# A change to a kernel

A Trainium2 kernel in raw Bass. Each change is traced through the code before it is run; then its result is given, and at the end why.

## The inputs

The reference program's inputs, by name, type and shape:

~~~text
x: float32 [6250, 128]
src: int32 [100000]
dst: int32 [100000]
edge_weight: float32 [100000]
L0_gnn_Wm1: float32 [256, 256]
L0_gnn_bm1: float32 [256]
L0_gnn_Wm2: float32 [256, 256]
L0_gnn_bm2: float32 [256]
L0_gnn_Wm3: float32 [256, 128]
L0_gnn_bm3: float32 [128]
L0_gnn_Wn1: float32 [256, 256]
L0_gnn_bn1: float32 [256]
L0_gnn_Wn2: float32 [256, 128]
L0_gnn_bn2: float32 [128]
L1_gnn_Wm: float32 [257, 128]
L1_gnn_bm: float32 [128]
L1_gnn_W1: float32 [256, 128]
L1_gnn_b1: float32 [128]
L1_gnn_W2: float32 [128, 128]
L1_gnn_b2: float32 [128]
~~~

## The kernel

This version passes the check below. Parts that the changes do not touch are left out, as marked.

~~~python
from contextlib import ExitStack
import numpy as np
import concourse.bass as bass
from concourse import mybir
from concourse.alu_op_type import AluOpType as ALU
F32 = mybir.dt.float32
BF16 = mybir.dt.bfloat16
I32 = mybir.dt.int32
ACT = mybir.ActivationFunctionType
N, E, D, H = 6250, 100000, 128, 256
P = 128
T = 512
G = T // P
U = 4
IT = -(-E // (T * U))
TILES = IT * U
EP = TILES * T
ROWS = EP // P
NB = -(-N // P)
NB += NB % 2
NP = NB * P
FAR = float(NP)
RESTART = -3.0e38
EPS = 1e-5
def at_least(eng, sem, value):
    if isinstance(value, int) and value <= 0:
        return
    eng.wait_ge(sem, value)
def over(eng, body, count):
    body(0)
    with eng.Fori(1, count - 1) as i:
        body(i)
    body(count - 1)
def staged(eng, body, stages):
    lead = (stages + 3) // 2
    pairs = (NB + stages - 1 + 1) // 2
# ... lines 37 to 51 left out
def rows(t, i, n=P):
    return t[n * i:n * i + n, :] if isinstance(i, int) else t[bass.ds(i * n, n), :]
def program(nc, d):
    ctx = ExitStack()
    with ctx:
        def sb(name, shape, dt=F32):
            return ctx.enter_context(nc.sbuf_tensor(name, shape, dt))
        def sem(name):
            return ctx.enter_context(nc.semaphore(name))
        def dram(name, shape, dt=F32):
            return nc.dram_tensor(name, shape, dt, kind="Internal").ap()
        a_t, b_t = dram("a_t", (NP, H)), dram("b_t", (NP, H))
        keep_t, pen_t = dram("keep_t", (EP,), BF16), dram("pen_t", (EP,), BF16)
        sum_t = dram("sum_t", (EP, H))
        z_t, p_t = dram("z_t", (NP, D)), dram("p_t", (NP, D))
        max_t = dram("max_t", (EP, D))
        diag = sb("diag", [P, 2 * P])
        ident = diag[:, 1:P + 1]
        below = diag[:, 0:P]
        wrap = diag[:, P:2 * P]
        wm1 = sb("wm1", [P, 2 * H])
        wm2 = sb("wm2", [P, 2, H])
        wm3 = sb("wm3", [P, 2, D])
        wn1 = sb("wn1", [P, 2, H])
        wn2 = sb("wn2", [P, 2, D])
        wd_s = sb("wd_s", [P, 2, D])
        ww = sb("ww", [1, D])
        w1 = sb("w1", [P, 2, D])
        w2 = sb("w2", [P, D])
# ... lines 81 to 88 left out
        eps = sb("eps", [P, 1])
        node = sb("node", [P, NB])
        node_i = sb("node_i", [P, NB], I32)
        src = sb("src", [P, ROWS], I32)
        dst = sb("dst", [P, ROWS], I32)
        cnt = sb("cnt", [P, NB + 1])
        tiles_le = sb("tiles_le", [P, NB])
# ... lines 96 to 100 left out
        s_turn, s_aggr = sem("pool_turn"), sem("dve_aggr")
        bank = [ctx.enter_context(nc.psum_tensor(f"bank{i}", [P, 512], F32)) for i in range(8)]
        with ExitStack() as sx:
            def tmp(name, shape, dt=F32):
                return sx.enter_context(nc.sbuf_tensor(name, shape, dt))
            W = EP // P
# ... lines 107 to 115 left out
            s_cast, s_coarse, s_idx = sem("s_cast"), sem("s_coarse"), sem("s_idx")
            s_row = [sem("s_row0"), sem("s_row1")]
            s_rowf, s_hit, s_cnt, s_deg_ps, s_deg = sem("s_rowf"), sem("s_hit"), sem("s_cnt"), sem("s_deg_ps"), sem("s_deg")
            s_zero = sem("s_zero")
            block = sx.enter_context(nc.Block())
            @block.sync
            def _(sp):
                sp.dma_start(cur_i[:, :], d["dst_cur"].rearrange("(p c) -> p c", p=P)).then_inc(s_edges, 16)
                sp.dma_start(prev_i[:, :], d["dst_prev"].rearrange("(p c) -> p c", p=P)).then_inc(s_edges, 16)
                sp.dma_start(last_i[:, :], d["dst_last"].partition_broadcast(P)).then_inc(s_edges, 16)
                sp.dma_start(src[:, :], d["src"]).then_inc(s_edges, 16)
                sp.dma_start(dst[:, :], d["dst"]).then_inc(s_edges, 16)
                halves = {"L0_gnn_Wm1": wm1.rearrange("p (a n) -> p a n", a=2), "L0_gnn_Wm2": wm2, "L0_gnn_Wm3": wm3,
                          "L0_gnn_Wn1": wn1, "L0_gnn_Wn2": wn2, "L1_gnn_W1": w1}
                for name, t in halves.items():
                    sp.dma_start(t[:, :, :], d[name].rearrange("(a p) n -> p a n", p=P)).then_inc(s_w, 16)
                sp.dma_start(wd_s[:, :, :], d["L1_gnn_Wm"][0:2 * D, :].rearrange("(a p) n -> p a n", p=P)).then_inc(s_w, 16)
                sp.dma_start(ww[:, :], d["L1_gnn_Wm"][2 * D:2 * D + 1, :]).then_inc(s_w, 16)
                sp.dma_start(w2[:, :], d["L1_gnn_W2"]).then_inc(s_w, 16)
                sp.dma_start(ab_bias[:, H:2 * H], d["L0_gnn_bm1"].partition_broadcast(P)).then_inc(s_w, 16)
                for name, t in {"L0_gnn_bm3": bm3, "L0_gnn_bn2": bn2, "L1_gnn_bm": bm, "L1_gnn_b2": b2}.items():
                    sp.dma_start(t[:, :], d[name].partition_broadcast(P)).then_inc(s_w, 16)
                for name, t in {"L0_gnn_bm2": bm2, "L0_gnn_bn1": bn1, "L1_gnn_b1": b1}.items():
                    sp.dma_start(t[:, :], d[name]).then_inc(s_w, 16)
                sp.wait_ge(s_mask, 2)
                sp.dma_start(keep_t.rearrange("(p c) -> p c", p=P), keep[:, :]).then_inc(s_mask_st, 16)
                sp.dma_start(pen_t.rearrange("(p c) -> p c", p=P), pen[:, :]).then_inc(s_mask_st, 16)
                sp.wait_ge(s_mask_st, 32)
                sp.wait_ge(s_edges, 5 * 16)
                sp.wait_ge(s_w, 17 * 16)
            @block.gpsimd
            def _(pool):
                pool.memset(diag[:, :], 0.0).then_inc(s_diag, 1)
                pool.wait_ge(s_diag, 1)
                pool.affine_select(out=diag[:, :], in_=diag[:, :], compare_op=ALU.not_equal, fill=1.0, base=1,
                                   pattern=[[-1, 2 * P]], channel_multiplier=1).then_inc(s_diag, 1)
                pool.iota(node_i[:, :], pattern=[[P, NB]], base=0, channel_multiplier=1).then_inc(s_iota, 1)
                def fetch_row(b, q):
                    pool.wait_ge(s_idx, b + 1)
                    pool.sem_inc(s_turn, 1)
                    pool.indirect_dma_start(row_i[:, q, :], None, d["dst_rows"],
                                            bass.IndirectOffsetOnAxis(ap=idx[:, q:q + 1], axis=0)).then_inc(s_row[q], 16)
                staged(pool, lambda k, u, live: fetch_row(k, u), 1)
            @block.vector
            def _(dve):
# ... lines 161 to 165 left out
                dve.tensor_copy(prev[:, :], prev_i[:, :])
                dve.tensor_copy(last[:, :], last_i[:, :])
                dve.wait_ge(s_iota, 1)
                dve.tensor_copy(node[:, :], node_i[:, :]).then_inc(s_cast, 1)
                dve.wait_ge(s_cast, 1)
                dve.tensor_tensor(keep[:, :], cur[:, :], prev[:, :], ALU.is_equal).then_inc(s_mask, 1)
                dve.wait_ge(s_mask, 1)
                dve.tensor_scalar(pen[:, :], keep[:, :], -RESTART, RESTART, ALU.mult, ALU.add).then_inc(s_mask, 1)
                def count(k, u, live):
                    if live[2]:
                        b = k - 2
                        dve.wait_ge(s_row[u], (k - u) * 8 if not isinstance(k, int) else 16 * (k // 2))
                        at_least(dve, s_hit, b)
                        dve.tensor_copy(row_f[:, :], row_i[:, u, :]).then_inc(s_rowf, 1)
# ... lines 180 to 203 left out
            def _(pe):
                pe.wait_ge(s_diag, 2)
                pe.wait_ge(s_cnt, 1)
                pe.wait_ge(s_zero, 1)
                pe.matmul(bank[0][:, 0:NB], below, cnt[:, 1:NB + 1], start=True, stop=False)
                pe.matmul(bank[0][:, 0:NB], wrap, cnt[:, 0:NB], start=False, stop=True).then_inc(s_deg_ps, 1)
        with ExitStack() as sx:
            def tmp(name, shape, dt=F32):
                return sx.enter_context(nc.sbuf_tensor(name, shape, dt))
            xb, xt, ab = tmp("xb", [P, 2, D]), tmp("xt", [P, 2, P]), tmp("ab", [P, 2, 2 * H])
            s_x = [sem("s_x0"), sem("s_x1")]
            s_st = [sem("s_ab0"), sem("s_ab1")]
            s_xt_ps, s_xt, s_ab_ps, s_ab = sem("s_xt_ps"), sem("s_xt"), sem("s_ab_ps"), sem("s_ab")
            block = sx.enter_context(nc.Block())
            @block.sync
            def _(sp):
                def step(k, u, live):
                    if live[0]:
                        block_rows = rows(d["x"], k)
                        at_least(sp, s_xt_ps, k - 1)
                        sp.dma_start(xb[:, u, :], block_rows).then_inc(s_x[u], 16)
                    if live[3]:
                        b, q = k - 3, (u + 1) % 2
                        ra, rb = rows(a_t, b), rows(b_t, b)
                        sp.wait_ge(s_ab, b + 1)
                        sp.dma_start(ra, ab[:, q, 0:H]).then_inc(s_st[q], 16)
                        sp.dma_start(rb, ab[:, q, H:2 * H]).then_inc(s_st[q], 16)
                staged(sp, step, 4)
                for q in range(2):
                    sp.wait_ge(s_st[q], NB // 2 * 32)
            @block.tensor
            def _(pe):
                def step(k, u, live):
                    if live[1]:
                        b, q = k - 1, (u + 1) % 2
                        pe.wait_ge(s_x[q], 16 * ((b - q) // 2 + 1) if isinstance(b, int) else 8 * (b - q) + 16)
                        at_least(pe, s_xt, b - 1)
                        pe.transpose(bank[q][:, 0:P], xb[:, q, :], ident).then_inc(s_xt_ps, 1)
                    if live[2]:
                        b, q = k - 2, u
                        pe.wait_ge(s_xt, b + 1)
                        at_least(pe, s_ab, b - 1)
                        pe.matmul(bank[2 + q][:, :], xt[:, q, :], wm1[:, :], start=True, stop=True).then_inc(s_ab_ps, 1)
                staged(pe, step, 3)
            @block.scalar
            def _(act):
                def step(k, u, live):
                    if live[0]:
                        act.wait_ge(s_xt_ps, k + 1)
                        at_least(act, s_ab_ps, k - 1)
                        act.copy(xt[:, u, :], bank[u][:, 0:P]).then_inc(s_xt, 1)
                staged(act, step, 1)
            @block.vector
            def _(dve):
                def step(k, u, live):
                    if live[0]:
                        dve.wait_ge(s_ab_ps, k + 1)
                        at_least(dve, s_st[u], 32 * ((k - u) // 2) if isinstance(k, int) else 16 * (k - u))
                        dve.tensor_tensor(ab[:, u, :], bank[2 + u][:, :], ab_bias[:, :], ALU.add).then_inc(s_ab, 1)
                staged(dve, step, 1)
        with ExitStack() as sx:
            def tmp(name, shape, dt=F32):
                return sx.enter_context(nc.sbuf_tensor(name, shape, dt))
            ia, ib = tmp("ia", [P, U, G], I32), tmp("ib", [P, U, G], I32)
            ga, gb = tmp("ga", [P, U, G, H]), tmp("gb", [P, U, G, H])
            keep = tmp("keep0", [P, U, T], BF16)
            h1, h2 = tmp("h1", [P, 2, 2, T]), tmp("h2", [P, 2, 2, T])
            sc = tmp("sc", [P, 2, 2, T])
            rowed = tmp("rowed", [P, 2, G, H])
            s_idx = sem("l0_idx")
            s_g = [sem(f"l0_gather{s}") for s in range(U)]
            s_keep = [sem(f"l0_keep{s}") for s in range(U)]
            s_st = [sem(f"l0_store{s}") for s in range(2)]
            s_pre, s_h1, s_w2, s_h2 = sem("l0_pre"), sem("l0_h1"), sem("l0_w2"), sem("l0_h2")
            s_scan, s_out_ps, s_out, s_zero = sem("l0_scan"), sem("l0_out_ps"), sem("l0_out"), sem("l0_zero")
            pre, hid, back = bank[0:2], bank[2:4], bank[4:6]
            block = sx.enter_context(nc.Block())
            @block.gpsimd
            def _(pool):
                def body(i):
                    for s in range(U):
                        t = i * U + s
                        pool.wait_ge(s_idx, t + 1)
                        at_least(pool, s_pre, 2 * t - 2 * U + 2)
                        pool.sem_inc(s_turn, 1)
                        for j in range(G):
                            pool.indirect_dma_start(ga[:, s, j, :], None, a_t, bass.IndirectOffsetOnAxis(
                                ap=ia[:, s, j:j + 1], axis=0)).then_inc(s_g[s], 16)
                            pool.indirect_dma_start(gb[:, s, j, :], None, b_t, bass.IndirectOffsetOnAxis(
                                ap=ib[:, s, j:j + 1], axis=0)).then_inc(s_g[s], 16)
                over(pool, body, IT)
            @block.sync
            def _(sp):
                def masks(t, s):
                    sp.dma_start(keep[:, s, :], keep_t[bass.ds(t * T, T)].partition_broadcast(P)).then_inc(s_keep[s], 16)
                for s in range(U):
                    masks(s, s)
                def body(i):
                    for s in range(U):
                        t = i * U + s
                        out = sum_t[bass.ds(t * T, T), :].rearrange("(j p) f -> p j f", p=P)
                        sp.wait_ge(s_out, 2 * t + 2)
                        sp.dma_start(out, rowed[:, s % 2, :, :]).then_inc(s_st[s % 2], 16)
                        if not (isinstance(i, int) and i > 0):
                            nxt = keep_t[bass.ds(t * T + U * T, T)].partition_broadcast(P)
                            sp.wait_ge(s_scan, 2 * t + 2)
                            sp.dma_start(keep[:, s, :], nxt).then_inc(s_keep[s], 16)
                over(sp, body, IT)
                for q in range(2):
                    sp.wait_ge(s_st[q], TILES // 2 * 16)
            @block.tensor
            def _(pe):
                def transpose_in(t, s, first=False):
                    pe.wait_ge(s_g[s], (t - s) * 32 + 128)
                    for h in range(2):
                        at_least(pe, s_h1, 2 * t - 2 + h + 1)
                        for r in (ga, gb):
                            for j in range(G):
                                last = pe.matmul(pre[h][:, P * j:P * j + P], r[:, s, j, P * h:P * h + P], ident,
                                                 is_transpose=True, start=(r is ga and j == 0),
                                                 stop=(r is gb and j == G - 1))
                        last.then_inc(s_pre, 1)
                def layer2(t, s):
                    q = s % 2
                    pe.wait_ge(s_h1, 2 * t + 2)
                    for m in range(2):
                        at_least(pe, s_h2, 2 * t - 2 + m + 1)
                        for k in range(2):
                            last = pe.matmul(hid[m][:, :], wm2[:, k, P * m:P * m + P], h1[:, q, k, :],
                                             start=(k == 0), stop=(k == 1))
                        last.then_inc(s_w2, 1)
                def transpose_out(t, s):
                    q = s % 2
                    pe.wait_ge(s_scan, 2 * t + 2)
                    for c in range(2):
                        at_least(pe, s_out, 2 * t - 2 + c + 1)
                        for jj in range(2):
                            for h in range(2):
                                j = 2 * c + jj
                                last = pe.transpose(back[c][:, H * jj + P * h:H * jj + P * h + P],
                                                    sc[:, q, h, P * j:P * j + P], ident)
                        last.then_inc(s_out_ps, 1)
                transpose_in(0, 0)
                def body(i):
                    for s in range(U):
                        t = i * U + s
                        if not (isinstance(i, int) and i > 0 and s == U - 1):
                            transpose_in(t + 1, (s + 1) % U)
                        layer2(t, s)
                        if not (isinstance(t, int) and t == 0):
                            transpose_out(t - 1, (s - 1) % U)
                over(pe, body, IT)
                transpose_out(TILES - 1, U - 1)
            @block.scalar
            def _(act):
                def relu1(t, s):
                    at_least(act, s_w2, 2 * t - 2)
                    for h in range(2):
                        act.wait_ge(s_pre, 2 * t + h + 1)
                        act.activation(h1[:, s % 2, h, :], pre[h][:, :], ACT.Relu).then_inc(s_h1, 1)
                def relu2(t, s):
                    for m in range(2):
                        act.wait_ge(s_w2, 2 * t + m + 1)
                        at_least(act, s_scan, 2 * t - 4 + m + 1)
                        act.activation(h2[:, s % 2, m, :], hid[m][:, :], ACT.Relu, bias=bm2[:, m:m + 1]).then_inc(s_h2, 1)
                def copy_out(t, s):
                    q = s % 2
                    at_least(act, s_st[q], ((t - q) // 2 * 16) if isinstance(t, int) else (t - q) * 8)
                    for c in range(2):
                        act.wait_ge(s_out_ps, 2 * t + c + 1)
                        act.copy(rowed[:, q, 2 * c:2 * c + 2, :].rearrange("p j f -> p (j f)"), back[c][:, :]).then_inc(s_out, 1)
                relu1(0, 0)
                def body(i):
                    for s in range(U):
                        t = i * U + s
                        if not (isinstance(i, int) and i > 0 and s == U - 1):
                            relu1(t + 1, (s + 1) % U)
                        relu2(t, s)
                        if not (isinstance(t, int) and t == 0):
                            copy_out(t - 1, (s - 1) % U)
                over(act, body, IT)
                copy_out(TILES - 1, U - 1)
            @block.vector
            def _(dve):
                dve.memset(sc[:, 1, :, T - 1:T], 0.0).then_inc(s_zero, 1)
                for s in range(U):
                    dve.tensor_copy(ia[:, s, :], src[:, G * s:G * s + G])
                    dve.tensor_copy(ib[:, s, :], dst[:, G * s:G * s + G]).then_inc(s_idx, 1)
                dve.wait_ge(s_zero, 1)
                def body(i):
                    for s in range(U):
                        t, q = i * U + s, s % 2
                        dve.wait_ge(s_keep[s], i * 16 + 16)
                        at_least(dve, s_out_ps, 2 * t - 2)
                        for h in range(2):
                            dve.wait_ge(s_h2, 2 * t + h + 1)
                            at_least(dve, s_scan, 2 * t - 2 + h + 1)
                            dve.tensor_tensor_scan(sc[:, q, h, :], keep[:, s, :], h2[:, q, h, :],
                                                   sc[:, 1 - q, h, T - 1:T], ALU.mult, ALU.add).then_inc(s_scan, 1)
                        if not (isinstance(i, int) and i > 0):
                            nxt = (i * U + U + s) * G
                            dve.tensor_scalar(ia[:, s, :], src[:, bass.ds(nxt, G)], 1.0, None, ALU.mult)
                            dve.tensor_scalar(ib[:, s, :], dst[:, bass.ds(nxt, G)], 1.0, None, ALU.mult).then_inc(s_idx, 1)
                over(dve, body, IT)
        with ExitStack() as sx:
            def tmp(name, shape, dt=F32):
                return sx.enter_context(nc.sbuf_tensor(name, shape, dt))
# ... lines 411 to 431 left out
            def loads(b, q, each=16):
                return each * ((b - q) // 2 + 1) if isinstance(b, int) else (each // 2) * (b - q) + each
            block = sx.enter_context(nc.Block())
            S = 8
            @block.gpsimd
            def _(pool):
                def step(k, u, live):
                    if live[0]:
                        pool.wait_ge(s_idx, k + 1)
                        at_least(pool, s_ht_ps, k - 1)
                        pool.sem_inc(s_turn, 1)
                        pool.indirect_dma_start(hg[:, u, :], None, sum_t, bass.IndirectOffsetOnAxis(
                            ap=idx[:, u:u + 1], axis=0)).then_inc(s_g[u], 16)
                staged(pool, step, 1)
# ... lines 446 to 603 left out
        with ExitStack() as sx:
            def tmp(name, shape, dt=F32):
                return sx.enter_context(nc.sbuf_tensor(name, shape, dt))
# ... lines 607 to 621 left out
            def _(pool):
                def body(i):
                    for s in range(U):
                        t = i * U + s
                        pool.wait_ge(s_idx, t + 1)
                        at_least(pool, s_pre, t - U + 1)
                        pool.sem_inc(s_turn, 1)
                        for j in range(G):
                            pool.indirect_dma_start(gp[:, s, j, :], None, p_t, bass.IndirectOffsetOnAxis(
                                ap=ia[:, s, j:j + 1], axis=0)).then_inc(s_g[s], 16)
                over(pool, body, IT)
# ... lines 633 to 664 left out
                def transpose_out(t, s):
                    q = s % 2
                    pe.wait_ge(s_scan, t + 1)
                    at_least(pe, s_out, t - 1)
                    for j in range(G):
                        last = pe.transpose(back[q][:, P * j:P * j + P], sc[:, q, P * j:P * j + P], ident)
                    last.then_inc(s_out_ps, 1)
                def body(i):
                    for s in range(U):
                        t = i * U + s
                        message(t, s)
                        if not (isinstance(t, int) and t == 0):
                            transpose_out(t - 1, (s - 1) % U)
# ... lines 678 to 680 left out
            def _(act):
                def body(i):
                    for s in range(U):
                        t, q = i * U + s, s % 2
                        act.wait_ge(s_out_ps, t + 1)
                        at_least(act, s_st[q], ((t - q) // 2 * 16) if isinstance(t, int) else (t - q) * 8)
                        act.copy(rowed[:, q, :, :].rearrange("p j f -> p (j f)"), back[q][:, :]).then_inc(s_out, 1)
                over(act, body, IT)
# ... lines 689 to 706 left out
        with ExitStack() as sx:
            def tmp(name, shape, dt=F32):
                return sx.enter_context(nc.sbuf_tensor(name, shape, dt))
# ... lines 710 to 727 left out
            S = 7
            @block.gpsimd
            def _(pool):
                def step(k, u, live):
                    if live[0]:
                        pool.wait_ge(s_idx, k + 1)
                        at_least(pool, s_m1, k - 1)
                        pool.sem_inc(s_turn, 1)
                        pool.indirect_dma_start(mg[:, u, :], None, max_t, bass.IndirectOffsetOnAxis(
                            ap=idx[:, u:u + 1], axis=0)).then_inc(s_g[u], 16)
                staged(pool, step, 1)
# ... lines 739 to 859 left out
WEIGHTS = ["L0_gnn_Wm1", "L0_gnn_bm1", "L0_gnn_Wm2", "L0_gnn_bm2", "L0_gnn_Wm3", "L0_gnn_bm3", "L0_gnn_Wn1",
           "L0_gnn_bn1", "L0_gnn_Wn2", "L0_gnn_bn2", "L1_gnn_Wm", "L1_gnn_bm", "L1_gnn_W1", "L1_gnn_b1",
           "L1_gnn_W2", "L1_gnn_b2"]
def kernel(**inputs):
# ... lines 864 to 867 left out
    def padded(a, size, fill):
        out = _np.full((size,) + a.shape[1:], fill, a.dtype)
        out[:a.shape[0]] = a
        return out
    def by_partition(a):
        return _np.ascontiguousarray(padded(a, EP, 0).reshape(ROWS, P).T)
    src, dst = _np.asarray(inputs["src"]), _np.asarray(inputs["dst"])
    dst_cur = padded(dst, EP, NP)
    dst_prev = _np.full((EP,), -1, dst.dtype)
    dst_prev[1:] = dst_cur[:-1]
    arrays = {
# ... lines 879 to 882 left out
        "dst_prev": dst_prev,
        "dst_last": _np.ascontiguousarray(dst_cur[P - 1::P]),
        "dst_rows": dst_cur.reshape(ROWS, P),
        "edge_weight": padded(_np.asarray(inputs["edge_weight"]), EP, 0).reshape(1, EP),
    }
    for name in WEIGHTS:
        arrays[name] = _np.ascontiguousarray(inputs[name])
# ... lines 890 to 893 left out
    for name, a in arrays.items():
        feed[f"in_{name}"] = a
        d[name] = nc.dram_tensor(f"in_{name}", a.shape, _mybir.dt.from_np(a.dtype), kind="ExternalInput").ap()
    d["out"] = nc.dram_tensor("out_rows", (NP, D), F32, kind="ExternalOutput").ap()
# ... lines 898 to 901 left out
~~~

## The check

Each version is built for the chip and then run in the instruction-level simulator with its race detector on. The run must end, and the outputs must be finite and agree with the reference within bounds. A version can fail by a data race, a semaphore race, a deadlock, NaN or inf, wrong values, a read of memory that it has not written, or a refusal by the build. The simulator fills memory that was never written with NaN and refuses most reads of bytes that still belong to an earlier tile. The race detector takes semaphore waits and drains, with what follows from them, as order. Queue order serves between TensorE's matmuls and transposes, except in the row-tile case below; on another engine it does not order a compute instruction's write after an earlier compute instruction's read, whatever the distance. It also counts as data races, when nothing orders them, two engines on one PSUM bank and 32-partition quadrant, reads included; two matmuls from different row tiles of one tiling mode into one bank and quadrant; and two Pool instructions in which different Q7 cores both read or both write the same 16 partitions, the cores being counted from each operand's start partition. A wait on an engine's compute instruction covers its earlier compute instructions. Most reads of SBUF or PSUM bytes last written under another tensor's name are refused, padding included.

## Change 1, to the kernel above

~~~diff
--- before.py
+++ after.py
@@ -4,6 +4,7 @@
 from concourse import mybir
 from concourse.alu_op_type import AluOpType as ALU
 F32 = mybir.dt.float32
+F32R = mybir.dt.float32r
 BF16 = mybir.dt.bfloat16
 I32 = mybir.dt.int32
 ACT = mybir.ActivationFunctionType
@@ -22,6 +23,8 @@
 FAR = float(NP)
 RESTART = -3.0e38
 EPS = 1e-5
+WIN = 64
+SPAN_ROWS = EP // (2 * T)
 def at_least(eng, sem, value):
     if isinstance(value, int) and value <= 0:
         return
@@ -62,6 +65,8 @@
             return nc.dram_tensor(name, shape, dt, kind="Internal").ap()
         a_t, b_t = dram("a_t", (NP, H)), dram("b_t", (NP, H))
         keep_t, pen_t = dram("keep_t", (EP,), BF16), dram("pen_t", (EP,), BF16)
+        bh_t, bl_t = dram("bh_t", (NP, H)), dram("bl_t", (NP, H))
+        rel_t = dram("rel_t", (EP,), BF16)
         sum_t = dram("sum_t", (EP, H))
         z_t, p_t = dram("z_t", (NP, D)), dram("p_t", (NP, D))
         max_t = dram("max_t", (EP, D))
@@ -71,6 +76,7 @@
         wrap = diag[:, P:2 * P]
         wm1 = sb("wm1", [P, 2 * H])
         wm2 = sb("wm2", [P, 2, H])
+        wm2_hi, wm2_lo = sb("wm2_hi", [P, 2, H], F32R), sb("wm2_lo", [P, 2, H], F32R)
         wm3 = sb("wm3", [P, 2, D])
         wn1 = sb("wn1", [P, 2, H])
         wn2 = sb("wn2", [P, 2, D])
@@ -89,6 +95,9 @@
         eps = sb("eps", [P, 1])
         node = sb("node", [P, NB])
         node_i = sb("node_i", [P, NB], I32)
+        in_win, in_high = sb("in_win", [P, 1]), sb("in_high", [P, 1])
+        tile_first = sb("tile_first", [1, TILES], I32)
+        span = sb("span", [1, 1], I32)
         src = sb("src", [P, ROWS], I32)
         dst = sb("dst", [P, ROWS], I32)
         cnt = sb("cnt", [P, NB + 1])
@@ -116,7 +125,11 @@
             s_cast, s_coarse, s_idx = sem("s_cast"), sem("s_coarse"), sem("s_idx")
             s_row = [sem("s_row0"), sem("s_row1")]
             s_rowf, s_hit, s_cnt, s_deg_ps, s_deg = sem("s_rowf"), sem("s_hit"), sem("s_cnt"), sem("s_deg_ps"), sem("s_deg")
-            s_zero = sem("s_zero")
+            s_zero, s_span, s_two, s_rel = sem("s_zero"), sem("s_span"), sem("s_two"), sem("s_rel")
+            two_i, two = tmp("two_i", [SPAN_ROWS, 2 * T], I32), tmp("two", [SPAN_ROWS, 2 * T])
+            rel = tmp("rel", [SPAN_ROWS, 2 * T], BF16)
+            tile_last = tmp("tile_last", [1, TILES], I32)
+            first_f, spans = tmp("first_f", [1, TILES]), tmp("spans", [1, TILES])
             block = sx.enter_context(nc.Block())
             @block.sync
             def _(sp):
@@ -125,6 +138,9 @@
                 sp.dma_start(last_i[:, :], d["dst_last"].partition_broadcast(P)).then_inc(s_edges, 16)
                 sp.dma_start(src[:, :], d["src"]).then_inc(s_edges, 16)
                 sp.dma_start(dst[:, :], d["dst"]).then_inc(s_edges, 16)
+                sp.dma_start(two_i[:, :], d["dst_cur"].rearrange("(p c) -> p c", c=2 * T)).then_inc(s_two, 16)
+                sp.dma_start(tile_first[:, :], d["tile_first"]).then_inc(s_two, 16)
+                sp.dma_start(tile_last[:, :], d["tile_last"]).then_inc(s_two, 16)
                 halves = {"L0_gnn_Wm1": wm1.rearrange("p (a n) -> p a n", a=2), "L0_gnn_Wm2": wm2, "L0_gnn_Wm3": wm3,
                           "L0_gnn_Wn1": wn1, "L0_gnn_Wn2": wn2, "L1_gnn_W1": w1}
                 for name, t in halves.items():
@@ -140,7 +156,9 @@
                 sp.wait_ge(s_mask, 2)
                 sp.dma_start(keep_t.rearrange("(p c) -> p c", p=P), keep[:, :]).then_inc(s_mask_st, 16)
                 sp.dma_start(pen_t.rearrange("(p c) -> p c", p=P), pen[:, :]).then_inc(s_mask_st, 16)
-                sp.wait_ge(s_mask_st, 32)
+                sp.wait_ge(s_rel, 2)
+                sp.dma_start(rel_t.rearrange("(p c) -> p c", c=2 * T), rel[:, :]).then_inc(s_mask_st, 16)
+                sp.wait_ge(s_mask_st, 48)
                 sp.wait_ge(s_edges, 5 * 16)
                 sp.wait_ge(s_w, 17 * 16)
             @block.gpsimd
@@ -168,9 +186,28 @@
                 dve.wait_ge(s_iota, 1)
                 dve.tensor_copy(node[:, :], node_i[:, :]).then_inc(s_cast, 1)
                 dve.wait_ge(s_cast, 1)
+                dve.tensor_scalar(in_high[:, :], node[:, 0:1], float(WIN), float(WIN), ALU.is_ge, ALU.mult).then_inc(s_cast, 1)
+                dve.wait_ge(s_cast, 2)
+                dve.tensor_tensor(in_win[:, :], node[:, 0:1], in_high[:, :], ALU.subtract)
                 dve.tensor_tensor(keep[:, :], cur[:, :], prev[:, :], ALU.is_equal).then_inc(s_mask, 1)
                 dve.wait_ge(s_mask, 1)
                 dve.tensor_scalar(pen[:, :], keep[:, :], -RESTART, RESTART, ALU.mult, ALU.add).then_inc(s_mask, 1)
+                dve.wait_ge(s_two, 3 * 16)
+                dve.tensor_copy(two[:, :], two_i[:, :]).then_inc(s_span, 1)
+                dve.tensor_copy(first_f[:, :], tile_first[:, :]).then_inc(s_span, 1)
+                dve.wait_ge(s_span, 2)
+                for c in range(2):
+                    dve.tensor_scalar(rel[:, T * c:T * c + T], two[:, T * c:T * c + T], two[:, T * c:T * c + 1],
+                                      None, ALU.subtract).then_inc(s_rel, 1)
+                dve.tensor_tensor(spans[:, :], tile_last[:, :], first_f[:, :], ALU.subtract).then_inc(s_span, 1)
+                dve.wait_ge(s_span, 3)
+                dve.reduce_max(first_f[:, 0:1], spans[:, :], mybir.AxisListType.X).then_inc(s_span, 1)
+                dve.wait_ge(s_span, 4)
+                dve.tensor_copy(span[:, :], first_f[:, 0:1])
+                dve.wait_ge(s_w, 17 * 16)
+                dve.tensor_copy(wm2_hi[:, :, :], wm2[:, :, :]).then_inc(s_span, 1)
+                dve.wait_ge(s_span, 5)
+                dve.tensor_tensor(wm2_lo[:, :, :], wm2[:, :, :], wm2_hi[:, :, :].bitcast(F32), ALU.subtract)
                 def count(k, u, live):
                     if live[2]:
                         b = k - 2
@@ -211,6 +248,8 @@
             def tmp(name, shape, dt=F32):
                 return sx.enter_context(nc.sbuf_tensor(name, shape, dt))
             xb, xt, ab = tmp("xb", [P, 2, D]), tmp("xt", [P, 2, P]), tmp("ab", [P, 2, 2 * H])
+            b_hi, b_lo = tmp("b_hi", [P, 2, H], F32R), tmp("b_lo", [P, 2, H], F32R)
+            s_bh, s_bl = sem("s_bh"), sem("s_bl")
             s_x = [sem("s_x0"), sem("s_x1")]
             s_st = [sem("s_ab0"), sem("s_ab1")]
             s_xt_ps, s_xt, s_ab_ps, s_ab = sem("s_xt_ps"), sem("s_xt"), sem("s_ab_ps"), sem("s_ab")
@@ -224,13 +263,16 @@
                         sp.dma_start(xb[:, u, :], block_rows).then_inc(s_x[u], 16)
                     if live[3]:
                         b, q = k - 3, (u + 1) % 2
-                        ra, rb = rows(a_t, b), rows(b_t, b)
+                        ra, rb, rh, rl = (rows(t, b) for t in (a_t, b_t, bh_t, bl_t))
                         sp.wait_ge(s_ab, b + 1)
                         sp.dma_start(ra, ab[:, q, 0:H]).then_inc(s_st[q], 16)
                         sp.dma_start(rb, ab[:, q, H:2 * H]).then_inc(s_st[q], 16)
+                        sp.wait_ge(s_bl, b + 1)
+                        sp.dma_start(rh, b_hi[:, q, :].bitcast(F32)).then_inc(s_st[q], 16)
+                        sp.dma_start(rl, b_lo[:, q, :].bitcast(F32)).then_inc(s_st[q], 16)
                 staged(sp, step, 4)
                 for q in range(2):
-                    sp.wait_ge(s_st[q], NB // 2 * 32)
+                    sp.wait_ge(s_st[q], NB // 2 * 64)
             @block.tensor
             def _(pe):
                 def step(k, u, live):
@@ -252,78 +294,131 @@
                         act.wait_ge(s_xt_ps, k + 1)
                         at_least(act, s_ab_ps, k - 1)
                         act.copy(xt[:, u, :], bank[u][:, 0:P]).then_inc(s_xt, 1)
-                staged(act, step, 1)
+                    if live[2]:
+                        b = k - 2
+                        act.wait_ge(s_ab, b + 1)
+                        act.copy(b_hi[:, u, :], ab[:, u, H:2 * H]).then_inc(s_bh, 1)
+                staged(act, step, 3)
             @block.vector
             def _(dve):
                 def step(k, u, live):
                     if live[0]:
                         dve.wait_ge(s_ab_ps, k + 1)
-                        at_least(dve, s_st[u], 32 * ((k - u) // 2) if isinstance(k, int) else 16 * (k - u))
+                        at_least(dve, s_st[u], 64 * ((k - u) // 2) if isinstance(k, int) else 32 * (k - u))
                         dve.tensor_tensor(ab[:, u, :], bank[2 + u][:, :], ab_bias[:, :], ALU.add).then_inc(s_ab, 1)
-                staged(dve, step, 1)
+                    if live[1]:
+                        b, v = k - 1, 1 - u
+                        dve.wait_ge(s_bh, b + 1)
+                        dve.tensor_tensor(b_lo[:, v, :], ab[:, v, H:2 * H], b_hi[:, v, :].bitcast(F32),
+                                          ALU.subtract).then_inc(s_bl, 1)
+                staged(dve, step, 2)
         with ExitStack() as sx:
             def tmp(name, shape, dt=F32):
                 return sx.enter_context(nc.sbuf_tensor(name, shape, dt))
             ia, ib = tmp("ia", [P, U, G], I32), tmp("ib", [P, U, G], I32)
             ga, gb = tmp("ga", [P, U, G, H]), tmp("gb", [P, U, G, H])
-            keep = tmp("keep0", [P, U, T], BF16)
+            keep, rel = tmp("keep0", [P, U, T], BF16), tmp("rel0", [P, U, T], BF16)
+            win, sel = tmp("win", [P, U, H], F32R), tmp("sel", [P, 2, T], F32R)
+            h1_hi, h1_lo = tmp("h1_hi", [P, 2, 2, T], F32R), tmp("h1_lo", [P, 2, 2, T], F32R)
             h1, h2 = tmp("h1", [P, 2, 2, T]), tmp("h2", [P, 2, 2, T])
             sc = tmp("sc", [P, 2, 2, T])
             rowed = tmp("rowed", [P, 2, G, H])
+            hid, back = bank[2:4], bank[4:6]
+            pre = [bank[0:2], bank[6:8]]
             s_idx = sem("l0_idx")
             s_g = [sem(f"l0_gather{s}") for s in range(U)]
             s_keep = [sem(f"l0_keep{s}") for s in range(U)]
+            s_rel = [sem(f"l0_rel{s}") for s in range(U)]
+            s_win = [sem(f"l0_win{s}") for s in range(U)]
             s_st = [sem(f"l0_store{s}") for s in range(2)]
-            s_pre, s_h1, s_w2, s_h2 = sem("l0_pre"), sem("l0_h1"), sem("l0_w2"), sem("l0_h2")
+            s_sel, s_pre, s_hi, s_lo, s_w2, s_h2 = (sem("l0_" + x) for x in "sel pre hi lo w2 h2".split())
             s_scan, s_out_ps, s_out, s_zero = sem("l0_scan"), sem("l0_out_ps"), sem("l0_out"), sem("l0_zero")
-            pre, hid, back = bank[0:2], bank[2:4], bank[4:6]
+            s_h1 = s_lo
+            def ends(i, s, ahead):
+                return isinstance(i, int) and i * U + s + ahead >= TILES
+            def either(eng, short, long):
+                widest = eng.value_load(span[0:1, 0:1], min_val=0, max_val=N)
+                with eng.If(widest < WIN):
+                    short()
+                with eng.Else():
+                    long()
             block = sx.enter_context(nc.Block())
             @block.gpsimd
             def _(pool):
-                def body(i):
-                    for s in range(U):
-                        t = i * U + s
-                        pool.wait_ge(s_idx, t + 1)
-                        at_least(pool, s_pre, 2 * t - 2 * U + 2)
-                        pool.sem_inc(s_turn, 1)
-                        for j in range(G):
-                            pool.indirect_dma_start(ga[:, s, j, :], None, a_t, bass.IndirectOffsetOnAxis(
-                                ap=ia[:, s, j:j + 1], axis=0)).then_inc(s_g[s], 16)
-                            pool.indirect_dma_start(gb[:, s, j, :], None, b_t, bass.IndirectOffsetOnAxis(
-                                ap=ib[:, s, j:j + 1], axis=0)).then_inc(s_g[s], 16)
-                over(pool, body, IT)
+                def gathers(both):
+                    def body(i):
+                        for s in range(U):
+                            t = i * U + s
+                            pool.wait_ge(s_idx, t + 1)
+                            at_least(pool, s_pre, 2 * t - 2 * U + 2)
+                            pool.sem_inc(s_turn, 1)
+                            for j in range(G):
+                                pool.indirect_dma_start(ga[:, s, j, :], None, a_t, bass.IndirectOffsetOnAxis(
+                                    ap=ia[:, s, j:j + 1], axis=0)).then_inc(s_g[s], 16)
+                                if both:
+                                    pool.indirect_dma_start(gb[:, s, j, :], None, b_t, bass.IndirectOffsetOnAxis(
+                                        ap=ib[:, s, j:j + 1], axis=0)).then_inc(s_g[s], 16)
+                    return lambda: over(pool, body, IT)
+                either(pool, gathers(False), gathers(True))
             @block.sync
             def _(sp):
-                def masks(t, s):
-                    sp.dma_start(keep[:, s, :], keep_t[bass.ds(t * T, T)].partition_broadcast(P)).then_inc(s_keep[s], 16)
-                for s in range(U):
-                    masks(s, s)
-                def body(i):
-                    for s in range(U):
-                        t = i * U + s
-                        out = sum_t[bass.ds(t * T, T), :].rearrange("(j p) f -> p j f", p=P)
-                        sp.wait_ge(s_out, 2 * t + 2)
-                        sp.dma_start(out, rowed[:, s % 2, :, :]).then_inc(s_st[s % 2], 16)
-                        if not (isinstance(i, int) and i > 0):
-                            nxt = keep_t[bass.ds(t * T + U * T, T)].partition_broadcast(P)
-                            sp.wait_ge(s_scan, 2 * t + 2)
-                            sp.dma_start(keep[:, s, :], nxt).then_inc(s_keep[s], 16)
-                over(sp, body, IT)
+                def window(base, s):
+                    for part, t in enumerate((bh_t, bl_t)):
+                        sp.dma_start(win[WIN * part:WIN * part + WIN, s, :].bitcast(F32),
+                                     t[bass.ds(base, WIN), :]).then_inc(s_win[s], 16)
+                def loads(short):
+                    def run():
+                        for s in range(U):
+                            sp.dma_start(keep[:, s, :], keep_t[T * s:T * s + T].partition_broadcast(P)).then_inc(s_keep[s], 16)
+                            if short:
+                                sp.dma_start(rel[:, s, :], rel_t[T * s:T * s + T].partition_broadcast(P)).then_inc(s_rel[s], 16)
+                                window(sp.value_load(tile_first[0:1, s:s + 1], min_val=0, max_val=N - 1), s)
+                        def body(i):
+                            for s in range(U):
+                                t = i * U + s
+                                if not ends(i, s, U):
+                                    nxt = t + U
+                                    kr = keep_t[bass.ds(nxt * T, T)].partition_broadcast(P)
+                                    if short:
+                                        rr = rel_t[bass.ds(nxt * T, T)].partition_broadcast(P)
+                                        base = sp.value_load(tile_first[0:1, bass.ds(nxt, 1)], min_val=0, max_val=N - 1)
+                                        sp.wait_ge(s_pre, 2 * t + 2)
+                                        sp.dma_start(rel[:, s, :], rr).then_inc(s_rel[s], 16)
+                                        window(base, s)
+                                    sp.wait_ge(s_scan, 2 * t + 2)
+                                    sp.dma_start(keep[:, s, :], kr).then_inc(s_keep[s], 16)
+                                out = sum_t[bass.ds(t * T, T), :].rearrange("(j p) f -> p j f", p=P)
+                                sp.wait_ge(s_out, 2 * t + 2)
+                                sp.dma_start(out, rowed[:, s % 2, :, :]).then_inc(s_st[s % 2], 16)
+                        over(sp, body, IT)
+                    return run
+                either(sp, loads(True), loads(False))
                 for q in range(2):
                     sp.wait_ge(s_st[q], TILES // 2 * 16)
             @block.tensor
             def _(pe):
-                def transpose_in(t, s, first=False):
+                def turned(banks, r, s, h, start, stop):
+                    for j in range(G):
+                        last = pe.matmul(banks[h][:, P * j:P * j + P], r[:, s, j, P * h:P * h + P], ident,
+                                         is_transpose=True, start=(start and j == 0), stop=(stop and j == G - 1))
+                    return last
+                def pre_long(t, s):
+                    q = s % 2
                     pe.wait_ge(s_g[s], (t - s) * 32 + 128)
                     for h in range(2):
-                        at_least(pe, s_h1, 2 * t - 2 + h + 1)
-                        for r in (ga, gb):
-                            for j in range(G):
-                                last = pe.matmul(pre[h][:, P * j:P * j + P], r[:, s, j, P * h:P * h + P], ident,
-                                                 is_transpose=True, start=(r is ga and j == 0),
-                                                 stop=(r is gb and j == G - 1))
-                        last.then_inc(s_pre, 1)
-                def layer2(t, s):
+                        at_least(pe, s_h1, 2 * t - 4 + h + 1)
+                        turned(pre[q], ga, s, h, True, False)
+                        turned(pre[q], gb, s, h, False, True).then_inc(s_pre, 1)
+                def pre_short(t, s):
+                    q = s % 2
+                    pe.wait_ge(s_sel, t + 1)
+                    pe.wait_ge(s_win[s], (t - s) * 8 + 32)
+                    pe.wait_ge(s_g[s], (t - s) * 16 + 64)
+                    for h in range(2):
+                        at_least(pe, s_lo, 2 * t - 4 + h + 1)
+                        pe.matmul(pre[q][h][:, :], win[:, s, P * h:P * h + P], sel[:, q, :], start=True, stop=False)
+                        turned(pre[q], ga, s, h, False, True).then_inc(s_pre, 1)
+                def layer2_long(t, s):
                     q = s % 2
                     pe.wait_ge(s_h1, 2 * t + 2)
                     for m in range(2):
@@ -331,6 +426,16 @@
                         for k in range(2):
                             last = pe.matmul(hid[m][:, :], wm2[:, k, P * m:P * m + P], h1[:, q, k, :],
                                              start=(k == 0), stop=(k == 1))
+                        last.then_inc(s_w2, 1)
+                def layer2_short(t, s):
+                    q = s % 2
+                    pe.wait_ge(s_lo, 2 * t + 2)
+                    for m in range(2):
+                        at_least(pe, s_h2, 2 * t - 2 + m + 1)
+                        pairs = [(w, r, k) for w, r in ((wm2_hi, h1_hi), (wm2_lo, h1_hi), (wm2_hi, h1_lo)) for k in range(2)]
+                        for n, (w, r, k) in enumerate(pairs):
+                            last = pe.matmul(hid[m][:, :], w[:, k, P * m:P * m + P], r[:, q, k, :],
+                                             start=(n == 0), stop=(n == len(pairs) - 1))
                         last.then_inc(s_w2, 1)
                 def transpose_out(t, s):
                     q = s % 2
@@ -343,24 +448,35 @@
                                 last = pe.transpose(back[c][:, H * jj + P * h:H * jj + P * h + P],
                                                     sc[:, q, h, P * j:P * j + P], ident)
                         last.then_inc(s_out_ps, 1)
-                transpose_in(0, 0)
-                def body(i):
-                    for s in range(U):
-                        t = i * U + s
-                        if not (isinstance(i, int) and i > 0 and s == U - 1):
-                            transpose_in(t + 1, (s + 1) % U)
-                        layer2(t, s)
-                        if not (isinstance(t, int) and t == 0):
-                            transpose_out(t - 1, (s - 1) % U)
-                over(pe, body, IT)
-                transpose_out(TILES - 1, U - 1)
+                def tiles(pre_of, layer2):
+                    def run():
+                        pre_of(0, 0)
+                        def body(i):
+                            for s in range(U):
+                                t = i * U + s
+                                if not ends(i, s, 1):
+                                    pre_of(t + 1, (s + 1) % U)
+                                layer2(t, s)
+                                if not (isinstance(t, int) and t == 0):
+                                    transpose_out(t - 1, (s - 1) % U)
+                        over(pe, body, IT)
+                        transpose_out(TILES - 1, U - 1)
+                    return run
+                either(pe, tiles(pre_short, layer2_short), tiles(pre_long, layer2_long))
             @block.scalar
             def _(act):
-                def relu1(t, s):
+                def relu1_long(t, s):
+                    q = s % 2
                     at_least(act, s_w2, 2 * t - 2)
                     for h in range(2):
                         act.wait_ge(s_pre, 2 * t + h + 1)
-                        act.activation(h1[:, s % 2, h, :], pre[h][:, :], ACT.Relu).then_inc(s_h1, 1)
+                        act.activation(h1[:, q, h, :], pre[q][h][:, :], ACT.Relu).then_inc(s_h1, 1)
+                def relu1_short(t, s):
+                    q = s % 2
+                    at_least(act, s_w2, 2 * t - 2)
+                    for h in range(2):
+                        act.wait_ge(s_pre, 2 * t + h + 1)
+                        act.activation(h1_hi[:, q, h, :], pre[q][h][:, :], ACT.Relu).then_inc(s_hi, 1)
                 def relu2(t, s):
                     for m in range(2):
                         act.wait_ge(s_w2, 2 * t + m + 1)
@@ -372,17 +488,21 @@
                     for c in range(2):
                         act.wait_ge(s_out_ps, 2 * t + c + 1)
                         act.copy(rowed[:, q, 2 * c:2 * c + 2, :].rearrange("p j f -> p (j f)"), back[c][:, :]).then_inc(s_out, 1)
-                relu1(0, 0)
-                def body(i):
-                    for s in range(U):
-                        t = i * U + s
-                        if not (isinstance(i, int) and i > 0 and s == U - 1):
-                            relu1(t + 1, (s + 1) % U)
-                        relu2(t, s)
-                        if not (isinstance(t, int) and t == 0):
-                            copy_out(t - 1, (s - 1) % U)
-                over(act, body, IT)
-                copy_out(TILES - 1, U - 1)
+                def tiles(relu1):
+                    def run():
+                        relu1(0, 0)
+                        def body(i):
+                            for s in range(U):
+                                t = i * U + s
+                                if not ends(i, s, 1):
+                                    relu1(t + 1, (s + 1) % U)
+                                relu2(t, s)
+                                if not (isinstance(t, int) and t == 0):
+                                    copy_out(t - 1, (s - 1) % U)
+                        over(act, body, IT)
+                        copy_out(TILES - 1, U - 1)
+                    return run
+                either(act, tiles(relu1_short), tiles(relu1_long))
             @block.vector
             def _(dve):
                 dve.memset(sc[:, 1, :, T - 1:T], 0.0).then_inc(s_zero, 1)
@@ -390,21 +510,46 @@
                     dve.tensor_copy(ia[:, s, :], src[:, G * s:G * s + G])
                     dve.tensor_copy(ib[:, s, :], dst[:, G * s:G * s + G]).then_inc(s_idx, 1)
                 dve.wait_ge(s_zero, 1)
-                def body(i):
-                    for s in range(U):
-                        t, q = i * U + s, s % 2
-                        dve.wait_ge(s_keep[s], i * 16 + 16)
-                        at_least(dve, s_out_ps, 2 * t - 2)
-                        for h in range(2):
-                            dve.wait_ge(s_h2, 2 * t + h + 1)
-                            at_least(dve, s_scan, 2 * t - 2 + h + 1)
-                            dve.tensor_tensor_scan(sc[:, q, h, :], keep[:, s, :], h2[:, q, h, :],
-                                                   sc[:, 1 - q, h, T - 1:T], ALU.mult, ALU.add).then_inc(s_scan, 1)
-                        if not (isinstance(i, int) and i > 0):
-                            nxt = (i * U + U + s) * G
-                            dve.tensor_scalar(ia[:, s, :], src[:, bass.ds(nxt, G)], 1.0, None, ALU.mult)
-                            dve.tensor_scalar(ib[:, s, :], dst[:, bass.ds(nxt, G)], 1.0, None, ALU.mult).then_inc(s_idx, 1)
-                over(dve, body, IT)
+                def selection(i, t, s):
+                    dve.wait_ge(s_rel[s], i * 16 + 16)
+                    at_least(dve, s_pre, 2 * t - 2)
+                    dve.tensor_scalar(sel[:, s % 2, :], rel[:, s, :], in_win[:, :], None, ALU.is_equal).then_inc(s_sel, 1)
+                def low_part(t, s):
+                    q = s % 2
+                    for h in range(2):
+                        dve.wait_ge(s_hi, 2 * t + h + 1)
+                        dve.scalar_tensor_tensor(h1_lo[:, q, h, :], pre[q][h][:, :], 0.0, h1_hi[:, q, h, :].bitcast(F32),
+                                                 ALU.max, ALU.subtract).then_inc(s_lo, 1)
+                def scans(t, i, s):
+                    q = s % 2
+                    dve.wait_ge(s_keep[s], i * 16 + 16)
+                    at_least(dve, s_out_ps, 2 * t - 2)
+                    for h in range(2):
+                        dve.wait_ge(s_h2, 2 * t + h + 1)
+                        at_least(dve, s_scan, 2 * t - 2 + h + 1)
+                        dve.tensor_tensor_scan(sc[:, q, h, :], keep[:, s, :], h2[:, q, h, :],
+                                               sc[:, 1 - q, h, T - 1:T], ALU.mult, ALU.add).then_inc(s_scan, 1)
+                def tiles(short):
+                    def run():
+                        if short:
+                            selection(0, 0, 0)
+                            selection(0, 1, 1)
+                            low_part(0, 0)
+                        def body(i):
+                            for s in range(U):
+                                t = i * U + s
+                                if short and not ends(i, s, 1):
+                                    low_part(t + 1, (s + 1) % U)
+                                if short and not ends(i, s, 2):
+                                    selection(i + (s + 2) // U, t + 2, (s + 2) % U)
+                                scans(t, i, s)
+                                if not ends(i, s, U):
+                                    nxt = (i * U + U + s) * G
+                                    dve.tensor_scalar(ia[:, s, :], src[:, bass.ds(nxt, G)], 1.0, None, ALU.mult)
+                                    dve.tensor_scalar(ib[:, s, :], dst[:, bass.ds(nxt, G)], 1.0, None, ALU.mult).then_inc(s_idx, 1)
+                        over(dve, body, IT)
+                    return run
+                either(dve, tiles(True), tiles(False))
         with ExitStack() as sx:
             def tmp(name, shape, dt=F32):
                 return sx.enter_context(nc.sbuf_tensor(name, shape, dt))
@@ -883,6 +1028,8 @@
         "dst_prev": dst_prev,
         "dst_last": _np.ascontiguousarray(dst_cur[P - 1::P]),
         "dst_rows": dst_cur.reshape(ROWS, P),
+        "tile_first": _np.ascontiguousarray(dst_cur[::T]).reshape(1, TILES),
+        "tile_last": _np.append(dst[T - 1::T], dst[-1:]).reshape(1, TILES),
         "edge_weight": padded(_np.asarray(inputs["edge_weight"]), EP, 0).reshape(1, EP),
     }
     for name in WEIGHTS:
~~~

### Trace

1. Hunks in order.
- Constants: F32R, WIN = 64, SPAN_ROWS = EP // 1024.
- DRAM: bh_t, bl_t (NP, H), and rel_t (EP) in bf16.
- Persistent SBUF: wm2_hi/lo, in_win, in_high, tile_first, span.
- First block: new semaphores s_span, s_two, s_rel; tiles two_i, two, rel, tile_last, first_f, spans; three loads, one store, about a dozen VectorE instructions.
- Second block: b_hi, b_lo, s_bh, s_bl; four stores per node block instead of two; ACT staged 3, VectorE staged 2.
- L0 block: rel0, win, sel, h1_hi, h1_lo; pre double-buffered over banks 0-1 and 6-7; each engine branches on span into a short or a long path.
- Host: tile_first, tile_last.

2. Numbers. IT = ceil(100000/2048) = 49, TILES = 196, EP = 100352, SPAN_ROWS = 98, NB = 50, NP = 6400. `dst[T-1::T]` has 195 entries, plus one is 196. dst_cur[::512] has 196, and the last starts at 99840, a real edge. Shapes agree.

3. First block, ordering. `dve.wait_ge(s_two, 3 * 16)` covers all three loads. two and first_f bring s_span to 2 before rel reads two. spans brings it to 3, so the reduction into first_f[:, 0:1] follows the read of first_f; 4 precedes the copy to span. wm2 is read after s_w reaches 17*16, the full count used by sync. wm2_lo waits for 5. in_high is read after s_cast 2. Could this VectorE wait close a cycle with sync? The weight loads are issued before sync's `sp.wait_ge(s_mask, 2)`, so no. rel's store waits s_rel 2, and the final count is 3*16 = 48. Closed.

4. Values of rel and in_win. in_high is 0 or 64, so in_win = p mod 64. rel is exact in bf16 for 0..63. Padding gives 6400 minus at most 6249, at least 151, and never rounds into 0..63. The short path is taken only if every real span is below 64. The selection then picks row rel from the high half and again from the low half: a sum of hi and lo. Closed.

5. Second block, slots. At step k VectorE writes ab[u] after s_st[u] >= 64*((k-u)/2): k=2 needs 64, k=3 (u=1) needs 64, k=48 needs 1536; the symbolic form 32*(k-u) agrees. Four stores of 16 give 64 per block. The last wait is 25*64 = 1600. b_hi(b) is written after s_ab b+1, hence after the stores of b-2. b_lo(b) is written at step b+1 after s_bh b+1, later than that same wait. Are VectorE's reads of old b_hi ordered? Stores rh and rl of b-2 waited `s_bl, b + 1`, and ab(b) waits for those stores. Does VectorE stall itself? Step k needs the stores of k-2, which need b_lo(k-2), issued at step k-1. No cycle. Stage indices 2 for ACT (b=k-2, same parity) and 1 for VectorE (v=1-u) fit. The body of staged is partly left out, so its trip generation is taken from its other uses.

6. L0, space. Block tiles: ga/gb 32 KiB; keep, rel, win, sel 16 KiB; h1_hi, h1_lo, h1, h2, sc, rowed 48 KiB; about 96 KiB in all. The persistent part is printed as a few tens of KiB. Far below 208 KiB.

7. Counts. s_g short: 4 gathers give 64; `(t - s) * 16 + 64` is 64 at t=0, 128 at t=4, 64*49 at i=48. s_win: two loads give 32; (t-s)*8+32 matches. s_rel and s_keep: i*16+16. Long s_g: 128i+128. `selection(i + (s + 2) // U, ...)` gives tile 4, slot 0, count 32 when t=2: correct. ends at i=48 stops look-ahead 1 at s=3, look-ahead 2 at s=2, and reloads everywhere.

8. Could a newer load fill an older count? Sync reloads rel[s] and win[s] after s_pre 2t+2. pre_short(t) waited s_sel t+1 and s_win, so both counts had been consumed and both buffers read. keep waits for s_scan 2t+2. Closed.

9. PSUM and h1. pre_short(t) into bank pair q waits s_lo >= 2t-4+h+1, that is low_part(t-2,h). low_part waits s_hi, so ACT and VectorE read one bank in sequence, and TensorE comes after both. At t=2 the value is 1 for h=0. `pre = [bank[0:2], bank[6:8]]` is disjoint from hid 2-3 and back 4-5. h1_hi(t) waits s_w2 2t-2, layer2(t-2) complete, and that itself waited s_lo, so VectorE's read of old h1_hi is also covered. h1_lo(t) inherits this through s_hi. sel(t) waits s_pre 2t-2, pre(t-2). s_lo is raised by VectorE in short and ACT in long, never both.

10. Accumulation. The matmul with start=True writes all 512 columns of a bank, setting the bits; the four fp32 transposes with start=False add. The Trainium skill's PSUM page excludes 1- and 2-byte transposes from accumulation, and reports that an fp32 transpose sets its bits; these are fp32, and the passing version accumulated them likewise. Groups m=0 and 1 in hid own separate banks.

11. Deadlock, middle trip t. TensorE: pre(t+1) needs sel(t+1), made in VectorE's trip t-1, and low_part(t-1). ACT: relu1(t+1) needs layer2(t-1). VectorE: low_part(t+1) needs only relu1(t+1), which ACT issues before relu2(t). selection(t+2) needs pre(t) and rel loaded in sync's trip t-2; sync reaches it after copy_out(t-3), which needs only scans(t-3). scans(t) needs relu2(t), hence layer2(t), hence low_part(t), from trip t-1. First trip: selection(0), selection(1), low_part(0) precede the loop, matching pre_of(0) and pre_of(1). Last trip: nothing beyond 195 is awaited. No cycle.

12. ia rewritten after scans(t): that follows layer2(t), pre(t), the s_g wait, so the gathers have read ia. ib has no short-path reader.

13. Bounds and initial contents. A window reaches at most row 6249+63 = 6312 < 6400; all 50 blocks write bh_t and bl_t. win is written on partitions 0-63 and 64-127 under its own name. The value loads of span and tile_first come in a later block than their writes.

14. Legality. low_part has one PSUM and one SBUF input. All SBUF inputs start at partition 0. Would an F32R load be refused as a cast on sync? The DMA page ties casts to GpSimd and says an F32R destination always casts; `.bitcast(F32)` on both directions makes it a plain copy. The values in bh_t and bl_t were already rounded by F32R writes. Whether the builder demands an F32R-typed producer for win is something the Trainium skill does not say. Register use of the added value loads on sync also cannot be counted.

15. Precision. hi*hi + lo*hi + hi*lo omits only lo*lo; selection by ones and zeros keeps b as hi+lo. That is near fp32.

16. Weighing. No race, miscount or cycle appears. The riskiest new access is the reuse of pre's banks by TensorE after two readers, closed by `at_least(pe, s_lo, 2 * t - 4 + h + 1)` with low_part's s_hi wait. What remains is a builder refusal over F32R or registers, without support in the lines. Forecast: it passes.

Verdict before the run: it passes the check (chance of passing: 79 in 100).

### Result

The version passed the check.

## Why change 1 passed

A near version failed with a data race:

~~~text
RaceCondition: Serialization hazard (Pool instruction with Q7 core 4 writing SBUF partitions 64-79 then Pool instruction with Q7 core 0 writing SBUF partitions 64-79): the earlier instruction is Pool instruction #8 and engine Pool is only synchronized with Pool instructions through #5 when the current instruction issues; two Q7 cores both reading, or both writing, the same 16 SBUF partitions at the same time can corrupt data and hang the Pool engine (seen on trn2 hardware). Make the Pool engine wait for the earlier instruction's completion before it issues the current one.
Earlier instruction:
[cut]
~~~

From that version to this one:

~~~diff
--- before.py
+++ after.py
@@ -96,5 +96,5 @@
         node = sb("node", [P, NB])
         node_i = sb("node_i", [P, NB], I32)
-        in_win, in_win_i = sb("in_win", [P, 1]), sb("in_win_i", [P, 1], I32)
+        in_win, in_high = sb("in_win", [P, 1]), sb("in_high", [P, 1])
         tile_first = sb("tile_first", [1, TILES], I32)
         span = sb("span", [1, 1], I32)
@@ -168,8 +168,5 @@
                 pool.affine_select(out=diag[:, :], in_=diag[:, :], compare_op=ALU.not_equal, fill=1.0, base=1,
                                    pattern=[[-1, 2 * P]], channel_multiplier=1).then_inc(s_diag, 1)
-                pool.iota(node_i[:, :], pattern=[[P, NB]], base=0, channel_multiplier=1)
-                for p in range(0, P, WIN):
-                    last = pool.iota(in_win_i[p:p + WIN, :], pattern=[[0, 1]], base=0, channel_multiplier=1)
-                last.then_inc(s_iota, 1)
+                pool.iota(node_i[:, :], pattern=[[P, NB]], base=0, channel_multiplier=1).then_inc(s_iota, 1)
                 def fetch_row(b, q):
                     pool.wait_ge(s_idx, b + 1)
@@ -188,7 +185,9 @@
                 dve.tensor_copy(last[:, :], last_i[:, :])
                 dve.wait_ge(s_iota, 1)
-                dve.tensor_copy(in_win[:, :], in_win_i[:, :])
                 dve.tensor_copy(node[:, :], node_i[:, :]).then_inc(s_cast, 1)
                 dve.wait_ge(s_cast, 1)
+                dve.tensor_scalar(in_high[:, :], node[:, 0:1], float(WIN), float(WIN), ALU.is_ge, ALU.mult).then_inc(s_cast, 1)
+                dve.wait_ge(s_cast, 2)
+                dve.tensor_tensor(in_win[:, :], node[:, 0:1], in_high[:, :], ALU.subtract)
                 dve.tensor_tensor(keep[:, :], cur[:, :], prev[:, :], ALU.is_equal).then_inc(s_mask, 1)
                 dve.wait_ge(s_mask, 1)
~~~

The easiest place to break was the fill of `in_win`, which needs the partition number mod 64. The near version built it on Pool with `pool.iota(in_win_i[p:p + WIN, :], ...)` for p = 0 and 64. Counted from the start partition, the p = 64 iota has core 0 on partitions 64-79. A 128-partition instruction starting at 0 has core 4 there.

The message names exactly that pair of cores, with Pool synchronized only through #5. Instruction #8 is likely the `node_i` iota: the p = 0 half stops at partition 63, and `affine_select`, the other full-height instruction that Pool has not waited for, comes earlier. No Pool wait stood between that iota and the halves.

The deciding rule is the message's: two Q7 cores both writing the same 16 partitions need a completion wait between them.

The passing version keeps one full-height iota, `pool.iota(node_i[:, :], ...).then_inc(s_iota, 1)`. The memset, affine_select and this iota all start at partition 0, so each 16 partitions keep one core.

VectorE derives the rest: `in_high` is 0 or 64, and `node[:, 0:1]` minus `in_high` gives p mod 64. `dve.wait_ge(s_cast, 1)` and `dve.wait_ge(s_cast, 2)` order the two reads.

The trace in hindsight. The forecast was right. Step 4 checked the value p mod 64 and step 3 the order behind it, but no step asked which Q7 cores write what, the risk the near run exposes. The PSUM reuse called riskiest in step 16 is sound: at t = 2, h = 0 the wait is `s_lo` 1.

Step 11 is false in "copy_out(t-3), which needs only scans(t-3)": TensorE issues `transpose_out(t-3)` after `pre_short(t-1)` and `layer2_short(t-2)`, and ACT issues the copy after `relu1_short(t-1)` and `relu2(t-2)`. Those come earlier than trip t, so no cycle follows.

Step 5 rested partly on left-out lines of `staged`. The pass settles step 14's doubts about the F32R producer of `win` and the registers, as far as build and simulator go; the chip was not run.

To carry over. When a change fills a per-partition constant on Pool by pieces, count the Q7 cores from each piece's start partition against the earlier Pool instructions on those partitions. Look for a completion wait between them, or for one instruction over all partitions with the remainder computed on VectorE.
